# A change to a kernel

A Trainium2 kernel in Tile for eight cores. Each change is traced through the code before it is run; then its result is given, and at the end why.

## The inputs

From the reference program:

~~~python
kernel_name = 'mk_cond_seq_d1_seqx_r2_45b632'
~~~

The reference program's inputs, by name, type and shape, before any split over the cores:

~~~text
x: bfloat16 [2, 2048, 512]
cond_1024: bfloat16 [2, 512]
L0_cond_Wqkv: bfloat16 [512, 1536]
L0_cond_Wproj: bfloat16 [512, 512]
L0_cond_bproj: bfloat16 [512]
L0_cond_W1: bfloat16 [512, 2048]
L0_cond_b1: bfloat16 [2048]
L0_cond_W2: bfloat16 [2048, 512]
L0_cond_b2: bfloat16 [512]
L0_cond_g1: bfloat16 [512]
L0_cond_be1: bfloat16 [512]
L0_cond_g2: bfloat16 [512]
L0_cond_be2: bfloat16 [512]
L0_cond_Wada: bfloat16 [512, 3072]
L0_cond_bada: bfloat16 [3072]
~~~

## The kernel

This version passes the check below.

~~~python
from contextlib import ExitStack
import concourse.bass as bass
from concourse import mybir
BF = mybir.dt.bfloat16
F32 = mybir.dt.float32
I32 = mybir.dt.int32
ALU = mybir.AluOpType
ACTF = mybir.ActivationFunctionType
ENG = mybir.EngineType
GROUPS = [list(range(8))]
D = 512
T = 2048
SCALE = 32.0 ** -0.5
def input_shard_spec():
    return {"x": (None, None, None)}
class Lag:
    def __init__(self, n):
        self.n = n
class Filler:
    def __init__(self):
        self.q = []
        self.now = 0
    def add(self, name, gen):
        self.q.append([name, gen, 0])
    def step(self, force=False):
        for e in list(self.q):
            if e[2] > self.now and not force:
                continue
            try:
                c = next(e[1])
            except StopIteration:
                self.q.remove(e)
                return 0.0
            if isinstance(c, Lag):
                e[2] = self.now + c.n
                return 0.0
            return c
        return None
    def run(self, budget):
        while budget > 0:
            c = self.step()
            if c is None:
                return 0.0
            budget -= c
        return budget
    def flush(self, name=None):
        while self.q and (name is None or any(e[0] == name for e in self.q)):
            if self.step() is None:
                self.now += 1
def kernel(tc, ins, outs):
    nc = tc.nc
    x, cond = ins["x"], ins["cond_1024"]
    Wqkv, Wproj, bproj = ins["L0_cond_Wqkv"], ins["L0_cond_Wproj"], ins["L0_cond_bproj"]
    W1, b1, W2, b2 = ins["L0_cond_W1"], ins["L0_cond_b1"], ins["L0_cond_W2"], ins["L0_cond_b2"]
    g1, be1, g2, be2 = ins["L0_cond_g1"], ins["L0_cond_be1"], ins["L0_cond_g2"], ins["L0_cond_be2"]
    Wada, bada = ins["L0_cond_Wada"], ins["L0_cond_bada"]
    out = outs[0]
    pid = nc.partition_id()
    bsel = nc.snap(nc.s_assert_within(pid >> 2, 0, 1))
    hg = nc.snap(nc.s_assert_within(pid & 3, 0, 3))
    with ExitStack() as es:
        cst = es.enter_context(tc.sbuf_pool(name="cst", bufs=1))
        wk = es.enter_context(tc.sbuf_pool(name="wk", bufs=2))
        ppool = es.enter_context(tc.sbuf_pool(name="pp", bufs=5))
        ps_s = es.enter_context(tc.psum_pool(name="ps_s", bufs=1))
        ps_av = es.enter_context(tc.psum_pool(name="ps_av", bufs=1))
        ps_g = es.enter_context(tc.psum_pool(name="ps_g", bufs=2))
        rows = cst.tile([24, 128], BF, name="rows")
        r4 = lambda ap: ap.rearrange("(k c) -> k c", c=128)
        xb = cst.tile([128, 16, D], BF, name="xb")
        xv = x.rearrange("b (n p) f -> b p n f", p=128)[bass.ds(bsel, 1)].rearrange("b p n f -> (b p) n f")
        wada = cst.tile([128, 4, 1024], BF, name="wada")
        wadb = cst.tile([128, 4, 2048], BF, name="wadb", tag="big")
        wadav = Wada.rearrange("(k p) n -> p k n", p=128)
        wq = cst.tile([128, 4, 3, 128], BF, name="wq")
        wqv = Wqkv.rearrange("(k p) (j h c) -> p k j h c", p=128, j=3, c=128)
        nc.sync.dma_start(out=wada[:, :, 0:512], in_=wadav[:, :, 0:512])
        nc.scalar.dma_start(out=rows[0:8, :], in_=cond.rearrange("b (k c) -> (b k) c", c=128))
        nc.scalar.dma_start(out=rows[8:16, :], in_=r4(bada[0:1024]))
        nc.scalar.dma_start(out=rows[16:20, :], in_=r4(g1))
        nc.scalar.dma_start(out=rows[20:24, :], in_=r4(be1))
        nc.scalar.preload_act_table_set("natural_log_exp_and_others")
        nc.sync.dma_start(out=xb[:, 0:4, :], in_=xv[:, 0:4, :])
        nc.sync.dma_start(out=wada[:, :, 512:1024], in_=wadav[:, :, 512:1024])
        for j in (1, 0, 2):
            nc.sync.dma_start(out=wq[:, :, j, :], in_=wqv[:, :, j, bass.ds(hg, 1), :].rearrange("p k h c -> p k (h c)"))
        nc.sync.dma_start(out=xb[:, 4:8, :], in_=xv[:, 4:8, :])
        nc.sync.dma_start(out=wadb[:], in_=wadav[:, :, 1024:3072])
        b1r = cst.tile([16, 128], BF, name="b1r")
        nc.sync.dma_start(out=b1r[:], in_=r4(b1))
        vecs = cst.tile([128, 8, D], BF, name="vecs")
        nc.sync.dma_start(out=vecs[:, 0:4, :], in_=bada[1024:3072].rearrange("(o n f) -> o n f", o=1, f=D).broadcast_to([128, 4, D]))
        for c in range(2, 4):
            nc.sync.dma_start(out=xb[:, 4 * c:4 * c + 4, :], in_=xv[:, 4 * c:4 * c + 4, :])
        for i, v in enumerate((bproj, b2, g2, be2)):
            nc.sync.dma_start(out=vecs[:, 4 + i, :], in_=v.rearrange("(o f) -> o f", o=1).broadcast_to([128, D]))
        xr = cst.tile([128, 4, D], BF, name="xr")
        for b in range(2):
            for q in range(4):
                src = x[b].rearrange("(q t s a) f -> s q t a f", q=4, t=4, s=8)[bass.ds(pid, 1)][:, q].rearrange("s t a f -> (s t) a f")
                nc.sync.dma_start(out=xr[64 * b:64 * b + 64, q, :], in_=src)
        wp = cst.tile([128, 4, D], BF, name="wp")
        nc.sync.dma_start(out=wp[:], in_=Wproj.rearrange("(k p) n -> p k n", p=128))
        w1 = cst.tile([128, 4, 2048], BF, name="w1")
        nc.sync.dma_start(out=w1[:], in_=W1.rearrange("(k p) n -> p k n", p=128))
        w2 = cst.tile([128, 16, D], BF, name="w2")
        nc.sync.dma_start(out=w2[:], in_=W2.rearrange("(k p) n -> p k n", p=128))
        ident = cst.tile([128, 128], BF, name="ident")
        nc.gpsimd.memset(ident[:], 0.0)
        nc.gpsimd.affine_select(out=ident[:], in_=ident[:], pattern=[[-1, 128]], compare_op=ALU.not_equal, fill=1.0, base=0, channel_multiplier=1)
        cap = cst.tile([128, 4, 128], BF, name="cap")
        nc.gpsimd.memset(cap[:], 3e38)
        nc.gpsimd.affine_select(out=cap[:], in_=cap[:], pattern=[[0, 4], [1, 128]], compare_op=ALU.is_ge, fill=0.0, base=0, channel_multiplier=-1)
        vv = cst.tile([128, 16, 4, 33], BF, name="vv")
        nc.gpsimd.memset(vv[:, :, :, 32:33], 1.0)
        epsc = cst.tile([128, 1], F32, name="epsc")
        nc.vector.memset(epsc[:], 1e-5)
        zero = cst.tile([128, 512], BF, name="zero")
        nc.vector.memset(zero[:], 0.0)
        es.enter_context(tc.manual_schedule(engines={ENG.PE, ENG.Activation, ENG.DVE, ENG.Pool}))
        warm = ps_g.tile([128, 512], F32, name="warm", tag="g")
        def warm_up(n):
            for _ in range(n):
                nc.tensor.matmul(warm[:], lhsT=zero[:, 0:128], rhs=zero[:], start=True, stop=True)
        def ln_stats(src, st):
            for i, t in enumerate(src):
                nc.vector.bn_stats(st[0][:, i, :], t)
            for i, t in enumerate(src):
                nc.vector.bn_aggr(st[1][:, i, :], st[0][:, i, :])
        def ln_rstd(st):
            nc.scalar.activation(st[2][:], st[1][:, :, 1], ACTF.Ln, bias=epsc[:])
            nc.scalar.activation(st[2][:], st[2][:], ACTF.Exp, scale=-0.5)
        def ln_shift(st):
            nc.vector.scalar_tensor_tensor(st[3][:], st[1][:, :, 0], -1.0, st[2][:], ALU.mult, ALU.mult)
        def ln_tiles(n):
            return [wk.tile([128, n, 6], F32, name=f"st{n}"), wk.tile([128, n, 2], F32, name=f"mv{n}"),
                    wk.tile([128, n], F32, name=f"rs{n}"), wk.tile([128, n], F32, name=f"nm{n}")]
        warm_up(4)
        tp = ps_g.tile([128, 24], BF, name="tp", tag="g")
        nc.tensor.transpose(tp[:], rows[:], ident[0:24, 0:24])
        warm_up(8)
        cols = cst.tile([128, 24], F32, name="cols")
        nc.vector.tensor_copy(cols[:], tp[:])
        sgm = cst.tile([128, 8], F32, name="sgm")
        nc.vector.tensor_scalar(sgm[:], cols[:, 0:8], -80.0, None, op0=ALU.max)
        nc.scalar.activation(sgm[:], sgm[:], ACTF.Exp, scale=-1.0)
        nc.vector.tensor_scalar(sgm[:], sgm[:], 1.0, None, op0=ALU.add)
        nc.vector.reciprocal(sgm[:], sgm[:])
        sil = cst.tile([128, 2, 4], BF, name="sil")
        nc.vector.tensor_tensor(sil[:].rearrange("p b k -> p (b k)"), cols[:, 0:8], sgm[:], ALU.mult)
        st0 = ln_tiles(4)
        xn0 = [xb[:, i, :] for i in range(4)]
        ln_stats(xn0, st0)
        ln_rstd(st0)
        ln_shift(st0)
        def normalise(c, st):
            for i in range(4):
                nc.vector.tensor_scalar(xb[:, 4 * c + i, :], xb[:, 4 * c + i, :], st[2][:, i:i + 1], st[3][:, i:i + 1], op0=ALU.mult, op1=ALU.add)
        normalise(0, st0)
        mps = ps_g.tile([128, 8, 2], F32, name="mps", tag="g")
        for ct in range(8):
            for k in range(4):
                nc.tensor.matmul(mps[:, ct, :], lhsT=wada[:, k, 128 * ct:128 * ct + 128], rhs=sil[:, :, k], start=(k == 0), stop=(k == 3))
        moda = cst.tile([128, 8], F32, name="moda")
        nc.vector.tensor_tensor(moda[:], mps[:, :, bass.ds(bsel, 1)].rearrange("p c o -> p (c o)"), cols[:, 8:16], ALU.add)
        G1 = cst.tile([128, 4], F32, name="G1")
        S1 = cst.tile([128, 4], F32, name="S1")
        nc.vector.scalar_tensor_tensor(G1[:], moda[:, 4:8], 1.0, cols[:, 16:20], ALU.add, ALU.mult)
        nc.vector.scalar_tensor_tensor(S1[:], moda[:, 4:8], 1.0, cols[:, 20:24], ALU.add, ALU.mult)
        nc.vector.tensor_tensor(S1[:], S1[:], moda[:, 0:4], ALU.add)
        qT = cst.tile([128, T], BF, name="qT")
        kT = cst.tile([128, T], BF, name="kT")
        def qkv(c):
            if c:
                st = ln_tiles(4)
                ln_stats([xb[:, 4 * c + i, :] for i in range(2)], [t[:, 0:2] for t in st])
                yield Lag(1)
                ln_stats([xb[:, 4 * c + i, :] for i in range(2, 4)], [t[:, 2:4] for t in st])
                yield Lag(2)
                ln_rstd(st)
                yield Lag(1)
                ln_shift(st)
                normalise(c, st)
                yield Lag(1)
            xmT = wk.tile([128, 4, 512], BF, name="xmT")
            for ct in range(4):
                t_ps = ps_g.tile([128, 512], BF, name="t_ps", tag="g")
                for i in range(4):
                    nc.tensor.transpose(t_ps[:, 128 * i:128 * i + 128], xb[:, 4 * c + i, 128 * ct:128 * ct + 128], ident[:])
                if c == 0 and ct % 2:
                    nc.scalar.activation(xmT[:, ct, :], t_ps[:], ACTF.Identity, scale=G1[:, ct:ct + 1], bias=S1[:, ct:ct + 1])
                else:
                    nc.vector.tensor_scalar(xmT[:, ct, :], t_ps[:], G1[:, ct:ct + 1], S1[:, ct:ct + 1], op0=ALU.mult, op1=ALU.add)
                yield 0.3
            yield Lag(1)
            for j, dst in ((1, kT), (0, qT)):
                p = ps_g.tile([128, 512], F32, name="qk_ps", tag="g")
                for k in range(4):
                    nc.tensor.matmul(p[:], lhsT=wq[:, k, j, :], rhs=xmT[:, k, :], start=(k == 0), stop=(k == 3))
                    if k % 2:
                        yield 0.5
                if c == 0 and j == 1:
                    nc.scalar.activation(dst[:, 512 * c:512 * c + 512], p[:], ACTF.Copy)
                else:
                    nc.vector.tensor_copy(dst[:, 512 * c:512 * c + 512], p[:])
            p = ps_g.tile([128, 4, 128], F32, name="v_ps", tag="g")
            for i in range(4):
                for k in range(4):
                    nc.tensor.matmul(p[:, i, :], lhsT=xmT[:, k, 128 * i:128 * i + 128], rhs=wq[:, k, 2, :], start=(k == 0), stop=(k == 3))
                if i % 2:
                    yield 0.5
            nc.vector.tensor_copy(vv[:, 4 * c:4 * c + 4, :, 0:32], p[:].rearrange("p t (h d) -> p t h d", h=4))
            yield 0.0
        mod = {}
        def token_mods():
            silr = cst.tile([128, 4, 2, 64], BF, name="silr")
            nc.vector.tensor_copy(silr[:], sil[:].rearrange("p b (k o) -> p k b o", o=1).to_broadcast([128, 4, 2, 64]))
            m = []
            for i in range(4):
                p = ps_g.tile([128, 512], F32, name="m_ps", tag="g")
                for k in range(4):
                    nc.tensor.matmul(p[:], lhsT=silr[:, k].rearrange("p b o -> p (b o)"), rhs=wadb[:, k, 512 * i:512 * i + 512], start=(k == 0), stop=(k == 3))
                    if k % 2:
                        yield 0.55
                t = cst.tile([128, 512], F32 if i != 1 else BF, name=f"mt{i}")
                nc.vector.tensor_tensor(t[:], p[:], vecs[:, i, :], ALU.add)
                m.append(t)
            mod["m"] = m
            tb = ps_g.tile([128, 16], BF, name="tb", tag="g")
            nc.tensor.transpose(tb[:], b1r[:], ident[0:16, 0:16])
            nc.vector.tensor_copy(b1c[:], tb[:])
            yield 0.1
        b1c = cst.tile([128, 16], F32, name="b1c")
        def mods_rest():
            gta, shm, scm, gtm = mod["m"]
            G2 = cst.tile([128, 512], BF, name="G2")
            S2 = cst.tile([128, 512], BF, name="S2")
            gb = cst.tile([128, 512], F32, name="gb")
            nc.gpsimd.tensor_tensor(gb[:], gta[:], vecs[:, 4, :], ALU.mult)
            xg = cst.tile([128, 4, 512], F32, name="xg")
            nc.gpsimd.tensor_tensor(xg[:, 0, :], xr[:, 0, :], gb[:], ALU.add)
            nc.gpsimd.tensor_scalar(scm[:], scm[:], 1.0, None, op0=ALU.add)
            nc.gpsimd.tensor_tensor(G2[:], scm[:], vecs[:, 6, :], ALU.mult)
            nc.gpsimd.tensor_tensor(S2[:], scm[:], vecs[:, 7, :], ALU.mult)
            nc.gpsimd.tensor_tensor(S2[:], S2[:], shm[:], ALU.add)
            gb2 = cst.tile([128, 512], F32, name="gb2")
            nc.gpsimd.tensor_tensor(gb2[:], gtm[:], vecs[:, 5, :], ALU.mult)
            for q in range(1, 4):
                nc.gpsimd.tensor_tensor(xg[:, q, :], xr[:, q, :], gb[:], ALU.add)
            mod.update(gta=gta, gtm=gtm, G2=G2, S2=S2, xg=xg, gb2=gb2)
        oins, ch = {}, {}
        def proj(qb):
            oin = oins[qb]
            t_ps = ps_g.tile([128, 4, 128], BF, name="t_ps", tag="g")
            for t in range(4):
                nc.tensor.transpose(t_ps[:, t, :], oin[:, t, :], ident[:])
            oT = wk.tile([128, 4, 2, 4, 16], BF, name="oT")
            for b in range(2):
                nc.vector.tensor_copy(oT[:, :, b], t_ps[:].rearrange("p t (b h a) -> p b h t a", b=2, h=4)[:, b])
            yield 0.3
            yield Lag(1)
            p = ps_g.tile([128, 512], F32, name="pr_ps", tag="g")
            for h in range(4):
                nc.tensor.matmul(p[:], lhsT=oT[:, h].rearrange("p b t a -> p (b t a)"), rhs=wp[:, h, :], start=(h == 0), stop=(h == 3))
                if h % 2:
                    yield 0.55
            x2 = wk.tile([128, 512], F32, name="x2")
            nc.vector.tensor_tensor(x2[:], p[:], mod["gta"][:], ALU.mult)
            nc.vector.tensor_tensor(x2[:], x2[:], mod["xg"][:, qb, :], ALU.add)
            st = ln_tiles(1)
            ln_stats([x2[:]], st)
            yield Lag(2)
            ln_rstd(st)
            yield Lag(1)
            ln_shift(st)
            xn = wk.tile([128, 512], BF, name="xn2")
            nc.vector.tensor_scalar(xn[:], x2[:], st[2][:], st[3][:], op0=ALU.mult, op1=ALU.add)
            nc.vector.tensor_tensor(xn[:], xn[:], mod["G2"][:], ALU.mult)
            nc.vector.tensor_tensor(xn[:], xn[:], mod["S2"][:], ALU.add)
            x2b = wk.tile([128, 512], F32, name="x2b", bufs=3)
            nc.gpsimd.tensor_tensor(x2b[:], x2[:], mod["gb2"][:], ALU.add)
            ch[qb] = dict(xn=xn, x2b=x2b)
            yield Lag(1)
        hsb = []
        def ffn1(qb, half):
            if not hsb:
                hsb.append(cst.tile([128, 2, 16, 128], F32, name="hs01", tag="big"))
            hs = hsb[0][:, half]
            xn = ch[qb]["xn"]
            t_ps = ps_g.tile([128, 4, 128], BF, name="t_ps", tag="g")
            for ct in range(4):
                nc.tensor.transpose(t_ps[:, ct, :], xn[:, 128 * ct:128 * ct + 128], ident[:])
            xT = wk.tile([128, 4, 128], BF, name="xT")
            nc.vector.tensor_copy(xT[:], t_ps[:])
            yield 0.3
            yield Lag(1)
            for g in range(4):
                hp = ps_g.tile([128, 4, 128], F32, name="h_ps", tag="g")
                for i in range(4):
                    ht = 4 * g + i
                    for k in range(4):
                        nc.tensor.matmul(hp[:, i, :], lhsT=w1[:, k, 128 * ht:128 * ht + 128], rhs=xT[:, k, :], start=(k == 0), stop=(k == 3))
                    if i % 2:
                        yield 0.5
                nc.vector.tensor_tensor(hs[:, 4 * g:4 * g + 4, :], hp[:], b1c[:, 4 * g:4 * g + 4].rearrange("p (g o) -> p g o", o=1).to_broadcast([128, 4, 128]), ALU.add)
            yield 0.0
        def ffn2(qb, hT):
            p = ps_g.tile([128, 512], F32, name="y_ps", tag="g")
            for k in range(16):
                nc.tensor.matmul(p[:], lhsT=hT[:, k, :], rhs=w2[:, k, :], start=(k == 0), stop=(k == 15))
                if k % 2:
                    yield 0.55
            y1 = wk.tile([128, 512], F32, name="y1")
            nc.vector.tensor_tensor(y1[:], p[:], mod["gtm"][:], ALU.mult)
            y = wk.tile([128, 512], BF, name="y")
            nc.vector.tensor_tensor(y[:], y1[:], ch[qb]["x2b"][:], ALU.add)
            Y = wk.tile([128, 8, 512], BF, name="Y")
            with tc.collective(replica_groups=GROUPS, shared_outs=[Y[:]], sems=1) as cc:
                inc = cc.remote_dma_broadcast_einops(Y[:], y[:], remote_sem=cc.sems[0], repeat="R (s a) f -> S (R a) s f", sizes={"a": 16})
                cc.wait_inc(cc.sems[0], inc, acquire=[Y[:]])
            for b in range(2):
                nc.sync.dma_start(out=out[b].rearrange("(q t p) f -> q p t f", q=4, t=4)[qb], in_=Y[:, 4 * b:4 * b + 4, :])
            yield 0.0
        units = []
        for qb in range(4):
            for j in range(4 * qb + 4):
                d = j - 4 * qb
                for hf in range(2):
                    q0 = max(256 * hf, 128 * d)
                    if q0 < 256 * hf + 256:
                        units.append((qb, j, hf, d, q0))
        s_all = ps_s.tile([128, 4, 512], F32, name="s_all")
        Ps, avs = {}, {}
        def qk(u):
            qb, j, hf, d, q0 = units[u]
            off = 256 * (u % 2)
            n = 256 * hf + 256 - q0
            for h in range(4):
                nc.tensor.matmul(s_all[:, h, off:off + n], lhsT=kT[32 * h:32 * h + 32, 128 * j:128 * j + 128],
                                 rhs=qT[32 * h:32 * h + 32, 512 * qb + q0:512 * qb + q0 + n], start=True, stop=True,
                                 tile_position=(32 * h, 0), skip_group_check=True)
        def exp(u):
            qb, j, hf, d, q0 = units[u]
            off = 256 * (u % 2)
            n = 256 * hf + 256 - q0
            P = ppool.tile([128, 4, 256], BF, name="P")
            Ps[u] = P
            nc.scalar.activation(P[:, :, 0:n], s_all[:, :, off:off + n], ACTF.Exp, scale=SCALE)
            if d >= 0 and q0 == 128 * d:
                nc.vector.tensor_tensor(P[:, :, 0:128], P[:, :, 0:128], cap[:], ALU.min)
        def pv(u):
            qb, j, hf, d, q0 = units[u]
            if j == 0 and hf == 0:
                avs[qb] = [ps_av.tile([128, 2, 4, 33], F32, name=f"av{i}") for i in range(2)]
            P = Ps.pop(u)
            for i in range(q0 // 128, 2 * hf + 2):
                for h in range(4):
                    nc.tensor.matmul(avs[qb][i // 2][:, i % 2, h, :], lhsT=P[:, h, 128 * i - q0:128 * i - q0 + 128], rhs=vv[:, j, h, :],
                                     start=(j == 0 and i % 2 == 0 and h == 0), stop=(d == i), skip_group_check=True)
        def finish_block(qb):
            av = avs.pop(qb)
            o = wk.tile([128, 4, 4, 32], BF, name="o")
            for i in range(2):
                rc = wk.tile([128, 2, 4, 1], F32, name="rc")
                nc.vector.reciprocal(rc[:], av[i][:, :, :, 32:33])
                nc.vector.tensor_tensor(o[:, 2 * i:2 * i + 2], av[i][:, :, :, 0:32], rc[:].to_broadcast([128, 2, 4, 32]), ALU.mult)
            oin = wk.tile([128, 4, 128], BF, name="oin")
            with tc.collective(replica_groups=GROUPS, shared_outs=[oin[:]], sems=1) as cc:
                inc = cc.remote_dma_broadcast_einops(oin[:], o[:].rearrange("p t h d -> p t (h d)"), remote_sem=cc.sems[0],
                                                     rearrange="R (S a) t c -> S (R a) t c")
                cc.wait_inc(cc.sems[0], inc, acquire=[oin[:]])
            oins[qb] = oin
        hT01 = cst.tile([128, 2, 16, 128], BF, name="hT01")
        def gelu(dst, src):
            nc.scalar.activation(dst.rearrange("p b c -> p (b c)"), src.rearrange("p b c -> p (b c)"), ACTF.Gelu)
        def chain(*gens):
            for g in gens:
                yield from g
        F = Filler()
        for _ in qkv(0):
            pass
        hT01 = []
        def start_block(qb):
            if qb == 0:
                F.add("q1", qkv(1))
                F.add("tm", token_mods())
                return 10.0
            if qb == 1:
                F.add("f0", chain(proj(0), ffn1(0, 0)))
                F.add("q2", qkv(2))
                return 12.0
            if qb == 2:
                F.add("f1", chain(proj(1), ffn1(1, 1)))
                F.add("q3", qkv(3))
                return 12.0
            if qb == 3:
                hT01.append(wk.tile([128, 2, 16, 128], BF, name="hT01", bufs=1))
                nc.scalar.activation(hT01[0][:].rearrange("p a b c -> p (a b c)"), hsb[0][:].rearrange("p a b c -> p (a b c)"), ACTF.Gelu)
                nc.scalar.preload_act_table_set("natural_log_exp_and_others")
                F.add("f2", chain(proj(2), ffn1(2, 0)))
                F.add("y0", ffn2(0, hT01[0][:, 0]))
                F.add("y1", ffn2(1, hT01[0][:, 1]))
                return 14.0
        per = 0.0
        fill = 0.0
        qk(0)
        for u in range(len(units)):
            qb = units[u][0]
            if u == 0 or units[u - 1][0] != qb:
                n = sum(1 for w in units if w[0] == qb)
                if qb:
                    F.flush()
                per = start_block(qb) / n
                fill = 0.0
            last = u + 1 == len(units)
            if not last and units[u + 1][0] != qb:
                F.flush(f"q{qb + 1}")
            exp(u)
            if not last:
                qk(u + 1)
            if u:
                pv(u - 1)
                if units[u - 1][0] != qb:
                    finish_block(qb - 1)
                    if qb == 1:
                        mods_rest()
            F.now = u
            fill = F.run(fill + per)
        pv(len(units) - 1)
        finish_block(3)
        hT2, hT3 = hT01[0][:, 0], hT01[0][:, 1]
        F.flush("f2")
        gelu(hT2, hsb[0][:, 0])
        F.flush()
        y2 = ffn2(2, hT2)
        pr = proj(3)
        nc.scalar.preload_act_table_set("natural_log_exp_and_others")
        for _ in range(4):
            next(y2)
        next(pr)
        next(pr)
        next(pr)
        next(pr)
        next(pr)
        for _ in y2:
            pass
        for _ in pr:
            pass
        for _ in ffn1(3, 1):
            pass
        for g in range(4):
            gelu(hT3[:, 4 * g:4 * g + 4, :], hsb[0][:, 1, 4 * g:4 * g + 4, :])
        for _ in ffn2(3, hT3):
            pass
~~~

## The check

Each version is built for the chip and then run in the instruction-level simulator with its race detector on. The run must end, and the outputs must be finite and agree with the reference within bounds. A version can fail by a data race, a semaphore race, a deadlock, NaN or inf, wrong values, a read of memory that it has not written, or a refusal by the build. The simulator fills memory that was never written with NaN and refuses most reads of bytes that still belong to an earlier tile. Tile gives a tile its slot at its first write; tiles of one tag take their slots in the order in which the code first writes them, while other ready work may be reordered; a deadlock over slots is found when the kernel is built.

## Change 1, to the kernel above

~~~diff
--- before.py
+++ after.py
@@ -22,9 +22,9 @@
         self.now = 0
     def add(self, name, gen):
         self.q.append([name, gen, 0])
-    def step(self, force=False):
+    def step(self, only=None):
         for e in list(self.q):
-            if e[2] > self.now and not force:
+            if e[2] > self.now or (only and e[0] != only):
                 continue
             try:
                 c = next(e[1])
@@ -34,6 +34,8 @@
             if isinstance(c, Lag):
                 e[2] = self.now + c.n
                 return 0.0
+            self.q.remove(e)
+            self.q.append(e)
             return c
         return None
     def run(self, budget):
@@ -45,7 +47,7 @@
         return budget
     def flush(self, name=None):
         while self.q and (name is None or any(e[0] == name for e in self.q)):
-            if self.step() is None:
+            if self.step(only=name) is None:
                 self.now += 1
 def kernel(tc, ins, outs):
     nc = tc.nc
@@ -330,22 +332,24 @@
                     if q0 < 256 * hf + 256:
                         units.append((qb, j, hf, d, q0))
         s_all = ps_s.tile([128, 4, 512], F32, name="s_all")
-        Ps, avs = {}, {}
+        Ps, avs, exps = {}, {}, {}
         def qk(u):
             qb, j, hf, d, q0 = units[u]
             off = 256 * (u % 2)
             n = 256 * hf + 256 - q0
             for h in range(4):
-                nc.tensor.matmul(s_all[:, h, off:off + n], lhsT=kT[32 * h:32 * h + 32, 128 * j:128 * j + 128],
+                mm = nc.tensor.matmul(s_all[:, h, off:off + n], lhsT=kT[32 * h:32 * h + 32, 128 * j:128 * j + 128],
                                  rhs=qT[32 * h:32 * h + 32, 512 * qb + q0:512 * qb + q0 + n], start=True, stop=True,
                                  tile_position=(32 * h, 0), skip_group_check=True)
+                if u:
+                    tc.declare_no_dep(mm.ins, exps[u - 1].ins, reason="the other half of each bank")
         def exp(u):
             qb, j, hf, d, q0 = units[u]
             off = 256 * (u % 2)
             n = 256 * hf + 256 - q0
             P = ppool.tile([128, 4, 256], BF, name="P")
             Ps[u] = P
-            nc.scalar.activation(P[:, :, 0:n], s_all[:, :, off:off + n], ACTF.Exp, scale=SCALE)
+            exps[u] = nc.scalar.activation(P[:, :, 0:n], s_all[:, :, off:off + n], ACTF.Exp, scale=SCALE)
             if d >= 0 and q0 == 128 * d:
                 nc.vector.tensor_tensor(P[:, :, 0:128], P[:, :, 0:128], cap[:], ALU.min)
         def pv(u):
@@ -380,41 +384,31 @@
         for _ in qkv(0):
             pass
         hT01 = []
-        def start_block(qb):
+        def gelu01():
+            hT01.append(wk.tile([128, 2, 16, 128], BF, name="hT01", bufs=1))
+            gelu(hT01[0][:].rearrange("p a b c -> p (a b) c"), hsb[0][:].rearrange("p a b c -> p (a b) c"))
+            nc.scalar.preload_act_table_set("natural_log_exp_and_others")
+            F.add("y", chain(ffn2(0, hT01[0][:, 0]), ffn2(1, hT01[0][:, 1])))
+            yield 0.0
+        def wait_for(qb):
+            while qb not in oins:
+                yield Lag(1)
             if qb == 0:
-                F.add("q1", qkv(1))
-                F.add("tm", token_mods())
-                return 10.0
-            if qb == 1:
-                F.add("f0", chain(proj(0), ffn1(0, 0)))
-                F.add("q2", qkv(2))
-                return 12.0
-            if qb == 2:
-                F.add("f1", chain(proj(1), ffn1(1, 1)))
-                F.add("q3", qkv(3))
-                return 12.0
-            if qb == 3:
-                hT01.append(wk.tile([128, 2, 16, 128], BF, name="hT01", bufs=1))
-                nc.scalar.activation(hT01[0][:].rearrange("p a b c -> p (a b c)"), hsb[0][:].rearrange("p a b c -> p (a b c)"), ACTF.Gelu)
-                nc.scalar.preload_act_table_set("natural_log_exp_and_others")
-                F.add("f2", chain(proj(2), ffn1(2, 0)))
-                F.add("y0", ffn2(0, hT01[0][:, 0]))
-                F.add("y1", ffn2(1, hT01[0][:, 1]))
-                return 14.0
-        per = 0.0
+                mods_rest()
+            yield Lag(3)
+        F.add("q", qkv(1))
+        F.add("f", chain(token_mods(), wait_for(0), proj(0), ffn1(0, 0), wait_for(1), proj(1), ffn1(1, 1), gelu01(), wait_for(2), proj(2), ffn1(2, 0)))
         fill = 0.0
         qk(0)
         for u in range(len(units)):
             qb = units[u][0]
-            if u == 0 or units[u - 1][0] != qb:
-                n = sum(1 for w in units if w[0] == qb)
-                if qb:
-                    F.flush()
-                per = start_block(qb) / n
-                fill = 0.0
+            F.now = u
             last = u + 1 == len(units)
             if not last and units[u + 1][0] != qb:
-                F.flush(f"q{qb + 1}")
+                F.flush("q")
+                F.now = u
+                if qb < 2:
+                    F.add("q", qkv(qb + 2))
             exp(u)
             if not last:
                 qk(u + 1)
@@ -422,14 +416,11 @@
                 pv(u - 1)
                 if units[u - 1][0] != qb:
                     finish_block(qb - 1)
-                    if qb == 1:
-                        mods_rest()
-            F.now = u
-            fill = F.run(fill + per)
+            fill = F.run(fill + 0.7)
         pv(len(units) - 1)
         finish_block(3)
         hT2, hT3 = hT01[0][:, 0], hT01[0][:, 1]
-        F.flush("f2")
+        F.flush("f")
         gelu(hT2, hsb[0][:, 0])
         F.flush()
         y2 = ffn2(2, hT2)
~~~

### Trace

1. The hunks in order.
 - `Filler.step`: `force` becomes `only`, and a generator that yields a cost moves to the back of the queue, so generators alternate.
 - `flush`: advances only the named generator.
 - `qk`: keeps each matmul's handle and calls `tc.declare_no_dep(mm.ins, exps[u - 1].ins, ...)`. This touches `s_all`, four PSUM banks.
 - `exp`: stores the activation in `exps[u]`.
 - `start_block` goes. `gelu01`, `wait_for` and one chain "f" replace it, with "q" for `qkv` and a later "y". These touch tags "g" and "big", `hT01`, `hsb`, `x2b`, `Y`.
 - Loop: `F.now = u` moves up, flush of "q" only, fixed budget 0.7, `mods_rest` moves into `wait_for(0)`.
 - Tail: `F.flush("f")`.

2. Unit counts. Block 0 has 6 units: the first half takes j=0,1 and the second takes j=0..3. Block 1 has 8+6=14, block 2 has 22, block 3 has 30, 72 in all. Last indices are 5, 19, 41 and 71.

3. Can `qkv(c)` be late for `qk`? At u=5, `F.flush("q")` drains `qkv(1)` before `qk(6)` is written. The same happens at u=19 and u=41 for `qkv(2)` and `qkv(3)`. During a lag `step` returns None and `now` rises, so the flush ends; `F.now = u` then restores the clock. This closes.

4. Is `mod` filled before it is read? `chain` runs `token_mods` to its end, then `wait_for(0)` calls `mods_rest()`, then `proj(0)` reads `mod["gta"]` and `mod["xg"]`. `oins[0]` is set at u=6 by `finish_block(0)`, before that trip's `F.run`. Generator bodies start lazily, so `proj(0)` looks up `oins[0]` only when reached. This closes.

5. Can PSUM tag "g", two slots, run out with alternating generators? `qkv` holds one tile across a yield (`qk_ps` or `v_ps`). `token_mods`, `proj`, `ffn1` and `ffn2` each hold at most one. Three generators coexist only while "q" runs `qkv(3)`, "y" exists and "f" sits in `wait_for(2)`. The last holds nothing, since `oins[2]` appears at u=42 and "q" is flushed at u=41. The live count is at most two. A tile held while another generator takes several in turn also arises in the old scheduler, when "y0" holds `y_ps` as "f2" takes four `h_ps`, so release goes by free slot there as well. No slot cycle appears.

6. Does `ffn2(0)` get written before `gelu(hT2, ...)` overwrites `hT01[0][:, 0]`? Costs are `qkv` 4.2, `token_mods` 4.5, `proj` plus `ffn1` 5.7, and the two `ffn2` 8.8 together. `token_mods` ends near u=6. `proj(0)` starts at u=9 after `Lag(3)`. Its block shares 0.7 per unit with `qkv(2)` and ends near u=23. `proj(1)` starts near u=26 and its `ffn1` ends near u=40, after which `gelu01` adds "y". Block 3 offers 30 × 0.7 = 21 against 8.8 + 5.7 = 14.5. Even if all of "f1" slipped into block 3, the demand would be 20.2. "y" is finished before the tail, and `hT01[0]` exists by then. This closes by count, with some margin.

7. Buffer reuse in the new order. `hs01` takes the "big" slot at `ffn1(0, 0)`, after `token_mods` has read `wadb`. `ffn1(2, 0)` rewrites half 0 of `hsb` after `gelu01` has read it, because both sit in one chain. `x2b` has three buffers for blocks 0, 1 and 2, and block 3's write comes after "y" ends. `oin(2)` at u=42 follows `proj(0)`. The control flow depends on no data, so all eight cores write the collectives in one order.

8. Shapes: `gelu01` passes `[128, 32, 128]` views and `gelu` flattens `b c`, giving 4096 elements in SBUF on ScalarE. That is legal. `exps[u - 1]` exists at `qk(u)`, since `exp(u)` precedes `qk(u + 1)` and `if u:` guards zero.

9. `s_all` is `[128, 4, 512]` F32: 2048 bytes per h, so each h is one full bank. `off = 256 * (u % 2)`, so consecutive units use the two halves of the same four banks. Take u=10. `exp(10)` reads columns 0–255 of banks 0–3 on all 128 partitions. `qk(11)` writes columns 256–511 of the same banks, also on 128 partitions. Bytes are disjoint; bank and quadrants are identical.

10. Does anything else order `qk(11)` against `exp(10)` once the declaration removes the edge? `qk(11)` must follow `exp(9)`, which read its half. On TensorE it stands behind `qk(10)`, `pv(8)` and filler; `pv(8)` needs `exp(8)` only. `exp(10)` needs `qk(10)` and follows `exp(9)` on ScalarE. Both become ready at about the end of `exp(9)`, and no wait connects them. `pv(10)`, which does wait on `exp(10)`, is written after `qk(12)`. The first trip is alike: `qk(1)` follows `qk(0)` at once on TensorE while `exp(0)` waits for `qk(0)`, so `qk(1)` may write as `exp(0)` reads.

11. Is disjointness within the bank enough, as the reason string "the other half of each bank" claims? The Trainium skill's page on PSUM (PSUM — Partial Sum Buffer) says a TensorE write and a ScalarE read in one bank and 32-partition quadrant collide even at disjoint columns. The hardware does not stall: it raises an error, and readers mostly get wrong data. The same page states the guard must be by bank and quadrant, not by address. The removed edge was that guard. An activation over up to 1024 elements per partition lasts long enough to overlap four 256-column matmuls on many trips.

12. Weighing: the scheduling rewrite holds in order, slots and values, with its thinnest point being step 6. The unordered bank sharing of step 10 begins with the first pair of units and recurs through all 72. It would be met as a PSUM bank conflict between TensorE and ScalarE, before any wrong value could be compared. The remaining doubt is whether the detector tests whole banks or only bytes. The forecast is a data race.

Verdict before the run: it fails with a data race (chance of passing: 19 in 100).

### Result

The version failed with a data race.

~~~text
concourse.bass_interp.WorkerRaceCondition: Worker process crashed during simulation: 1 (exit code 1), 2 (exit code 1), 3 (exit code 1), 4 (exit code 1), 5 (exit code 1), 6 (exit code 1), 7 (exit code 1), 8 (exit code 1)
Worker 1 raised bass_rust.PsumBankConflict: PSUM bank conflict (core 0): Activation READ(s_all_303) and the earlier PE WRITE(s_all_303) both use PSUM bank 0, partitions 0-31, and nothing orders them: the earlier instruction is PE instruction #180 and engine Activation is only synchronized with PE instructions through #178. Two engines may not access one 2048-byte PSUM bank within the same 32-partition quadrant at the same time, reads included and whether or not their bytes overlap (here partitions 0-127 on PE and 0-127 on Activation): the bank is one single-ported RAM per partition and the har [cut]
Prior Instruction I-367 :  PE Matmult out=[dt.float32@s_all_303_set+256:[[2048, 128], [1, 256]]] in=[dt.bfloat16@qT_300_set+256:[[2048, 32], [1, 256]], dt.bfloat16@kT_301_set:[[2048, 32], [1, 128]]] start_tensor_calc=True stop_tensor_calc=True tile_size=(32, 128) tile_position=(0, 0) ldweights=False  layer=timed_kernel
Current Instruction I-365 : ACT Activation wait:S[PE_88]>=89 out=[dt.bfloat16@P_364_set:[[1024, 128], [1, 1024]]] in=[dt.float32@s_all_303_set:[[2048, 128], [512, 4], [1, 256]], 0, 0.1767766952966369, 0] func=ActivationFunctionType.Exp  update:S[Activation_88]++1 layer=timed_kernel
Prior Instruction Traceback:
File "kernel.py", line 414, in kernel
qk(u + 1)
File "kernel.py", line 341, in qk
mm = nc.tensor.mat
~~~

## Trying a fix

Steps 9 to 11 found it. PE `I-367` is `qk(1)`, head 0, at `s_all_303_set+256`; Activation `I-365` is `exp(0)`, synchronized through PE #178, not #180. The repair restores this edge; packing heads into fewer banks would make different row tiles share one.

~~~diff
--- before.py
+++ after.py
@@ -342,6 +342,4 @@
                                  rhs=qT[32 * h:32 * h + 32, 512 * qb + q0:512 * qb + q0 + n], start=True, stop=True,
                                  tile_position=(32 * h, 0), skip_group_check=True)
-                if u:
-                    tc.declare_no_dep(mm.ins, exps[u - 1].ins, reason="the other half of each bank")
         def exp(u):
             qb, j, hf, d, q0 = units[u]
~~~

Without the declaration, each `qk(u + 1)` waits for `exp(u)` on their shared banks, as in the passing kernel. The patch adds no tile and leaves PSUM at eight banks: four for `s_all`, two for `av`, two for "g". The rewritten filler stays, so the remaining risk is a fault in its order that the early conflict hid. Steps 5 to 7 found none, and block 3 leaves room for "y"; a pass is likely. Chance of passing: 87 in 100.

The patched version passed the check.

The pass confirms that restoring the tracked edge removes the conflict, and that the rewritten filler builds and gives agreeing values with it. The patch cures the fault: `qk(u + 1)` again waits for `exp(u)`. It gives up only the overlap that the declaration asked for. The now unused `mm` and `exps` assignments stay and do no harm. No other declaration of this kind is printed. The patched version was not run on a chip.

## Why change 1 failed

The rule that decides the case is on the Trainium skill's PSUM page: two engines may not be in one bank and 32-partition quadrant at once, even on disjoint bytes. Before the change, Tile's tracked dependence made each `qk(u + 1)` wait for `exp(u)`.

On a chip, the same page reports `PSUM_COLLISION`, status 1004, and mostly wrong data for colliding readers if the two overlap. That overlap was not run on a chip.

The trace in hindsight. Steps 9 to 11 decided it; the result settles step 12's doubt whether the detector "tests whole banks or only bytes": it tests banks.

Step 10's example holds: at u=10 the loop writes `qk(11)` before `pv(9)`, so `pv(8)` precedes `qk(11)`, and of the activations it needs `exp(8)` only. The reported pair is that step's first trip.

Step 5 holds: "The live count is at most two" rests on "y" and "q" meeting only beside an idle "f". "y" is added inside the "f" chain, near u=40 by step 6's count, and until "q" is flushed at u=41 "f" can then only sit in `wait_for(2)` with no tile, which leaves at most two holders. The patched version leaves this scheduling as it was, and it built and ran without a deadlock.

To carry over. When a change removes a tracked dependence because two engines use different bytes of PSUM, check bank and 32-partition quadrant rather than columns. Where the two share both, the pair needs another wait that orders it, or the dependence must stay.
